# A change to a kernel

A Trainium2 kernel in raw Bass. Each change is traced through the code before it is run; then its result is given, and at the end why.

## The inputs

From the reference program:

~~~python
kernel_name = 'mk_flamingo_gated_d2_seqx_r4_d9bf8c'
~~~

The reference program's inputs, by name, type and shape:

~~~text
x: float32 [8, 512, 256]
ctx_1024: float32 [8, 512, 256]
mask_BxSxS2_ik0: int32 [8, 512, 512]
g_xattn: float32 [2]
g_ffn: float32 [2]
L0_xattn_Wq: float32 [256, 256]
L0_xattn_bq: float32 [256]
L0_xattn_Wk: float32 [256, 256]
L0_xattn_bk: float32 [256]
L0_xattn_Wv: float32 [256, 256]
L0_xattn_bv: float32 [256]
L0_xattn_Wo: float32 [256, 256]
L0_xattn_bo: float32 [256]
L0_ffn_w1: float32 [1024, 256]
L0_ffn_b1: float32 [1024]
L0_ffn_w2: float32 [256, 1024]
L0_ffn_b2: float32 [256]
L1_xattn_Wq: float32 [256, 256]
L1_xattn_bq: float32 [256]
L1_xattn_Wk: float32 [256, 256]
L1_xattn_bk: float32 [256]
L1_xattn_Wv: float32 [256, 256]
L1_xattn_bv: float32 [256]
L1_xattn_qn_scale: float32 [256]
L1_xattn_qn_bias: float32 [256]
L1_xattn_kn_scale: float32 [256]
L1_xattn_kn_bias: float32 [256]
L1_xattn_vn_scale: float32 [256]
L1_xattn_vn_bias: float32 [256]
L1_xattn_Wo: float32 [256, 256]
L1_xattn_bo: float32 [256]
L1_ffn_gate_w: float32 [256, 8]
L1_ffn_gate_b: float32 [8]
L1_ffn_w1: float32 [8, 256, 1024]
L1_ffn_w3: float32 [8, 256, 1024]
L1_ffn_w2: float32 [8, 1024, 256]
~~~

## The kernel

This version passes the check below. Parts that the changes do not touch are left out, as marked.

~~~python
# ... lines 1 to 5 stand in the diff
F32R = mybir.dt.float32r
I32, U32 = mybir.dt.int32, mybir.dt.uint32
ALU, ACT, AX = mybir.AluOpType, mybir.ActivationFunctionType, mybir.AxisListType
P = 128
BATCH, SEQ, D = 8, 512, 256
T = BATCH * SEQ
NT = T // P
TPB = SEQ // P
KC = D // P
H, DH = 16, D // 16
FF = 1024
FC = FF // P
NE, TOPK = 8, 2
BLK = 256
NBLK = T * TOPK // BLK + NE - 1
ROWS = NBLK * BLK
BT = BLK // P
WIDE = D + 2
# ... lines 24 to 26 left out
class Steps:
    def __init__(self, eng, sem):
        self.eng, self.sem, self.base, self.n = eng, sem, 0, 0
    def start(self, base):
        self.base, self.n = base, 0
    def done(self, ins):
        self.n += 1
        ins.then_inc(self.sem, 1)
    def wait(self):
        self.eng.wait_ge(self.sem, self.base + self.n)
def bcast_rows(vector_ap, n):
    return vector_ap.rearrange("(a n) -> a n", a=1).broadcast_to([P, n])
def row(vector_ap):
    return vector_ap.rearrange("(a n) -> a n", a=1)
QK_A, QK_B, FOLD = 6, 5, 4
QK_OWN = DH - QK_A - QK_B
PV_OWN = 7
# ... lines 44 to 50 stand in the diff
        sb = lambda n, s, d=F32: ctx.enter_context(nc.sbuf_tensor("a_" + n, s, d))
        sem = lambda n: ctx.enter_context(nc.semaphore("a_" + n))
        two = lambda n, s, d=F32: [sb(f"{n}{p}", s, d) for p in range(2)]
        wq = sb("wq", [P, KC, D])
        wkv = sb("wkv", [P, KC, 2 * D])
        wo = sb("wo", [P, KC, D])
        bias_row = sb("bias_row", [1, 4 * D])
# ... lines 58 to 63 stand in the diff
        shift = sb("shift", [P, NT])
        cT = two("cT", [P, KC, P])
        xn = two("xn", [P, D])
        xnT = sb("xnT", [P, KC, P])
# ... lines 68 to 80 left out
        on = two("on", [P, D])
# ... lines 82 to 96 left out
        ps = ctx.enter_context(nc.psum_tensor("a_ps", [P, 8, 512], F32))
        ps_T, ps_s, ps_q, ps_y = (ps[:, n, 0:D] for n in range(4))
        ps_kv, ps_x, ps_h = (ps[:, n, :] for n in range(4, 7))
        ps_o, ps_e = ps[:, 7, 0:D], ps[:, 7, D:D + PV_OWN * H]
        x_in = [sem(f"x_in{n}") for n in range(3)]
        biases_in, w_in, f_in, g_in, z_out = sem("biases_in"), sem("w_in"), sem("f_in"), sem("g_in"), sem("z_out")
        bias_split, consts, tanh_done = sem("bias_split"), sem("consts"), sem("tanh_done")
        stats_done, rstd_done, shift_done = sem("stats_done"), sem("rstd_done"), sem("shift_done")
        c_in, c_used = [sem(f"c_in{p}") for p in range(2)], sem("c_used")
# ... lines 106 to 120 left out
        heads = lambda a, n: a.rearrange("p (i d j) -> p i d j", i=n, d=DH)
# ... lines 122 to 133 left out
        def wait(eng, semaphore, count):
            if count > 0:
                eng.wait_ge(semaphore, count)
        block = ctx.enter_context(nc.Block())
        @block.sync
        def _(sp):
            xv = x.rearrange("(t p) d -> p t d", p=P)
            k2 = lambda w: w.rearrange("(c p) n -> p c n", p=P)
            cv = ctxT.rearrange("(c p) t -> p c t", p=P)
# ... lines 143 to 153 left out
            sp.dma_start(wkv[:, :, 0:D], k2(Wk)).then_inc(w_in, 16)
            sp.dma_start(wkv[:, :, D:2 * D], k2(Wv)).then_inc(w_in, 16)
            sp.dma_start(wq[:, :, :], k2(Wq)).then_inc(w_in, 16)
            sp.dma_start(wo[:, :, :], k2(Wo)).then_inc(w_in, 16)
            context(1)
            x_part(1)
            sp.dma_start(w1[:, :, :], k2(w1T)).then_inc(f_in, 16)
            sp.dma_start(w2[:, :, :], k2(w2T)).then_inc(f_in, 16)
            sp.dma_start(b1c[:, :], b1).then_inc(f_in, 16)
            sp.dma_start(b2_row[:, :], row(b2)).then_inc(f_in, 16)
            x_part(2)
            for t in range(2, NT):
                context(t)
                if t == TPB:
                    sp.wait_ge(consts, 7)
                    reps = ROWS // P // PER_ZERO
# ... lines 170 to 176 stand in the diff
            pool.dma_start(gl[:, 2:4], bcast_rows(g_ffn, 2)).then_inc(g_in, 16)
            pool.memset(ident_f[:, :], 0.0).then_inc(consts, 1)
            pool.memset(ones3[:, :], 1.0).then_inc(consts, 1)
            pool.memset(half[:, :], -0.5).then_inc(consts, 1)
            pool.wait_ge(consts, 3)
            pool.affine_select(out=ident_f[:, :], in_=ident_f[:, :], compare_op=ALU.not_equal, fill=1.0,
                               base=0, pattern=[[-1, P]], channel_multiplier=1).then_inc(consts, 1)
            pool.memset(ones_h[:, :], 1.0).then_inc(consts, 1)
            pool.memset(blank[:, :, 0:D + 1], 0.0).then_inc(consts, 1)
            pool.memset(blank[:, :, D + 1:WIDE].bitcast(I32), T).then_inc(consts, 1)
            def x_deviations(n):
                tiles = span(PARTS_OF_X[n])
                pool.wait_ge(stats_done, n + 1)
                pool.tensor_tensor(mu_rs[:, 1, tiles], eps_t[:, tiles], half[:, tiles], ALU.pow).then_inc(rstd_done, 1)
                pool.wait_ge(rstd_done, n + 1)
                pool.tensor_tensor(shift[:, tiles], shift[:, tiles], mu_rs[:, 1, tiles], ALU.mult).then_inc(shift_done, 1)
# ... lines 193 to 407 left out
        def _(dve):
            steps = Steps(dve, chain)
            def x_stats(n):
                tiles = PARTS_OF_X[n]
                dve.wait_ge(x_in[n], 16)
                for t in tiles:
                    steps.done(tile_stats(dve, X, stats, t))
                steps.wait()
                for t in tiles:
                    steps.done(dve.bn_aggr(mu_rs[:, :, t], stats[:, t, :]))
# ... lines 418 to 433 stand in the diff
                                             keys(k_sb[t % 2][:, 0:QK_OWN * H], QK_OWN), ALU.mult))
                steps.wait()
                wait(dve, s_ps, t - 1)
                dve.tensor_reduce(own_s[t % 2][:, :], own_qk[:, :].rearrange("p (n d) -> p n d", d=QK_OWN), AX.X, ALU.add)\
                    .then_inc(own_made, 1)
            def largest(t):
# ... lines 440 to 443 left out
                dve.tensor_tensor(sm[:, :].rearrange("p (i j) -> p i j", i=H), s3, wide(mx), ALU.subtract).then_inc(s_ready, 1)
# ... lines 445 to 462 left out
            def update(t):
                dve.wait_ge(y_ps, t + 1)
                dve.scalar_tensor_tensor(out=X[:, t, :], in0=ps_y, scalar=tg[:, 0:1], in1=X[:, t, :],
                                         op0=ALU.mult, op1=ALU.add).then_inc(y_used, 1)
                dve.wait_ge(y_used, t + 1)
                steps.done(tile_stats(dve, X, stats, t))
            def f_update(t):
                dve.wait_ge(f_out, t + 1)
                dve.tensor_tensor(X[:, t, :], ps_y, X[:, t, :], ALU.add).then_inc(f_used, 1)
                dve.wait_ge(f_used, t + 1)
                tile_stats(dve, X, stats, t)
            def f_layernorm(b):
# ... lines 475 to 478 left out
                steps.done(dve.tensor_scalar(shift[:, pair], mu_rs[:, 0, pair], -1.0, None, ALU.mult))
                dve.tensor_scalar(eps_t[:, pair], mu_rs[:, 1, pair], 1e-5, None, ALU.add).then_inc(f_stats, 1)
            def f_low(b):
                dve.wait_ge(x_high, b + 1)
# ... lines 483 to 489 stand in the diff
                if block_of(t, 4) is not None:
                    f_low(block_of(t, 4))
# ... lines 492 to 505 left out
                if t == -2:
                    x_stats(2)
# ... lines 508 to 513 stand in the diff
    return X[:, t, :]
def col(mu_rs, k, t):
    return mu_rs[:, k, t:t + 1] if isinstance(t, int) else mu_rs[:, k, bass.ds(t, 1)]
# ... lines 517 to 521 left out
def layernorm_stats(dve, steps, stats, mu_rs, var_eps, eps, stats_done, tiles):
# ... lines 523 to 525 left out
    dve.tensor_scalar_add(var_eps[:, span(tiles)], mu_rs[:, 1, span(tiles)], eps).then_inc(stats_done, 1)
# ... lines 527 to 532 left out
PARTS = 6
HROWS = PARTS * DH
MROWS = 2
# ... lines 536 to 551 stand in the diff
    return [n for n in range(NT) if split_of(n) == unit]
def group_at(unit):
    return unit // 4 if unit % 4 == 0 and 0 <= unit < NUNITS else None
def maxima_at(unit):
# ... lines 556 to 562 stand in the diff
def bank_m_events(unit):
    early, late = [], []
    if group_at(unit - 5) is not None:
# ... lines 566 to 568 left out
    if group_at(unit + 2) is not None:
        early.append(("rows", group_at(unit + 2)))
    b, u = divmod(unit, UNITS)
    if 1 <= b <= BATCH and u in (3, 4):
# ... lines 573 to 579 stand in the diff
        sem = lambda n: ctx.enter_context(nc.semaphore("x_" + n))
        two = lambda n, s, d=F32: [sb(f"{n}{p}", s, d) for p in range(2)]
        pair = lambda n: [sem(n + "0"), sem(n + "1")]
        QS = two("QS", [HROWS + MROWS, H, SEQ], BF16)
        KS = two("KS", [HROWS + MROWS, H, SEQ], BF16)
# ... lines 585 to 610 stand in the diff
        mx = two("mx", [P, 4, TPB])
        mp = two("mp", [P, TPB, MROWS, 4], BF16)
        rows = sb("rows", [MROWS * 4, SEQ], BF16)
# ... lines 614 to 616 left out
        OTn = sb("OTn", [P, GROUPS, SEQ])
        ones_k = OTn[:, 0, 0:D].bitcast(BF16)
        cT = lambda n: (parts[1][n - 2][:, 0, :, 0:2 * P].bitcast(F32) if 2 <= n < EARLY else cT_two[n % 2][:, :, :])
# ... lines 620 to 636 stand in the diff
        mq_in, mk_in = sem("mq_in"), sem("mk_in")
        q_masked, k_masked = sem("q_masked"), sem("k_masked")
        kv_ps, kv_var, kv_shift, kv_used = (sem(n) for n in ("kv_ps", "kv_var", "kv_shift", "kv_used"))
        xn_done, xT_ps, xT_sb = sem("xn_done"), sem("xT_ps"), sem("xT_sb")
# ... lines 641 to 647 stand in the diff
        st_ready, exp_done, pv_done, o_sb = sem("st_ready"), sem("exp_done"), sem("pv_done"), sem("o_sb")
        UNITS_RUN = range(FIRST_UNIT, LAST_UNIT)
        m_use, m_freed, m_before = {}, {}, {}
        last = None
        for unit in UNITS_RUN:
# ... lines 653 to 655 left out
                    if e[0] in ("spread", "output"):
                        m_freed[e] = len(m_freed) + 2
# ... lines 658 to 663 stand in the diff
            k2 = lambda w: w.rearrange("(c p) n -> p c n", p=P)
            cv = ctxT.rearrange("(c p) t -> p c t", p=P)
            def context(n):
# ... lines 667 to 711 stand in the diff
                sp.dma_start(wo[at, :, :], wo4[j // 2, j % 2]).then_inc(wo_in, 16)
                sp.dma_start(v_scale[at, :], v_s[j]).then_inc(wo_in, 16)
                sp.dma_start(v_shift[at, :], v_b[j]).then_inc(wo_in, 16)
            sp.dma_start(o_row, row(bo)).then_inc(wo_in, 16)
            for unit in UNITS_RUN:
                for n in tiles_at(unit + 4):
# ... lines 718 to 734 stand in the diff
                        keep_part(b, 0)
                    if spread_of(b) == unit:
                        keep_part(b, 1)
# ... lines 738 to 763 stand in the diff
                pool.tensor_tensor(mu_rs[:, 1, tiles], var_eps[:, tiles], half[:, tiles], ALU.pow).then_inc(rstd_done, 1)
            def kv_deviations(n):
# ... lines 766 to 769 left out
                pool.tensor_tensor(nm3[p][:, 1:3], nm3[p][:, 1:3], rs3[p][:, 1:3], ALU.mult).then_inc(kv_shift, 1)
            def q_deviations(n):
# ... lines 772 to 775 left out
                pool.tensor_tensor(nm3[p][:, 0:1], nm3[p][:, 0:1], rs3[p][:, 0:1], ALU.mult).then_inc(q_shift, 1)
            def part_at(n, k):
                b, j = divmod(n, TPB)
                return parts[b % 2][k][:, :, :, j * P:(j + 1) * P].rearrange("p k c n -> p (k c) n")
# ... lines 780 to 806 stand in the diff
                    q_deviations(n)
                if unit == FIRST_UNIT + 4:
# ... lines 809 to 812 left out
                for b, j in k_masks:
                    mask_of_k(b, j)
# ... lines 815 to 821 stand in the diff
                    mm = pe.matmul(bank_of(n), cT(n)[:, c, :], wkv[:, c, :], start=(c == 0), stop=False)
                mm.then_inc(c_used, 1)
                pe.matmul(bank_of(n), ones3[:, :], bias3[:, 1:3, :].rearrange("p k n -> p (k n)"), start=False, stop=True).then_inc(kv_ps, 1)
# ... lines 825 to 830 left out
            def project_q(n):
# ... lines 832 to 835 left out
                pe.matmul(out, ones3[:, :], bias3[:, 0, :], start=False, stop=True).then_inc(q_ps, 1)
            def turn_qk(n):
                pe.wait_ge(q_used, n + 1)
                for k in range(2):
                    for c in range(KC):
                        at = 2 * k + c
                        mm = pe.transpose(bank_of(n)[:, at * P:(at + 1) * P], t_qk(n)[:, k, c * P:(c + 1) * P], ident_f[:, :])
                mm.then_inc(turned, 1)
# ... lines 844 to 850 stand in the diff
                          start=True, stop=True).then_inc(s1_ps, 1)
            def scores(unit, k):
                b, u = divmod(unit, UNITS)
                g, kc = divmod(u, TPB)
                e, h = 4 * unit + k, 4 * g + k
                if unit == 0 and k == 0:
                    pe.wait_ge(full_done, EARLY)
                if u == 0 and k == 0:
                    pe.wait_ge(k_masked, TPB * (b + 1))
                if kc == 0 and k == 0:
                    pe.wait_ge(rows_in, 16 * MROWS * (GROUPS * b + g + 1))
# ... lines 862 to 877 left out
            def bank_m(event):
# ... lines 879 to 904 left out
                else:
                    q = n % TPB
                    for g in range(GROUPS):
# ... lines 908 to 923 stand in the diff
                            turn_qk(n)
                    for m in islice(maxima, 1):
# ... lines 926 to 932 left out
                for n in tiles_at(unit):
                    project_kv(n)
# ... lines 935 to 946 stand in the diff
            def copy_xT(n):
                act.wait_ge(xT_ps, n + 1)
                act.activation(xnT(n), bank_of(n)[:, 0:D], ACT.Copy).then_inc(xT_sb, 1)
            def normalise_kv(n):
# ... lines 951 to 954 left out
                if n > EARLY:
                    act.wait_ge(turned, n)
                act.activation(t_qk(n)[:, 1, :], bank_of(n)[:, 0:D], ACT.Identity, bias=nm[:, 1:2], scale=rs[:, 1:2])
                if b > 2:
                    act.wait_ge(pv_done, UNITS * (b - 2))
                act.activation(V[b % 3][:, j, :, 0:DH].rearrange("p (e c) d -> p c e d", c=2), by_head(bank_of(n)[:, D:2 * D]),
                               ACT.Identity, bias=nm[:, 2:3], scale=rs[:, 2:3]).then_inc(kv_used, 1)
# ... lines 962 to 965 left out
            def part_at(n, k):
                b, j = divmod(n, TPB)
# ... lines 968 to 985 stand in the diff
                if k == 0:
                    wait(act, pv_done, unit - 1)
                act.activation(PT[unit % 2][:, k, :], ps_st[e % 3], ACT.Exp, scale=DH ** -0.5).then_inc(exp_done, 1)
            def copy_o(g):
# ... lines 990 to 992 left out
                act.activation(OT[:, :], ps_o, ACT.Copy).then_inc(o_sb, 1)
            def copy_rows(g):
# ... lines 995 to 1009 stand in the diff
                            middle_part(n)
                    if k == 1:
                        for n in tiles_at(unit - 2):
                            copy_xT(n)
                    if k == 2:
# ... lines 1015 to 1021 stand in the diff
                        if group_at(unit + 2) is not None:
                            copy_rows(group_at(unit + 2))
                        if group_at(unit - 4) is not None:
# ... lines 1025 to 1032 stand in the diff
            def split_bias(whole, remainder, part):
                steps.done(dve.tensor_copy(part(0), whole))
                steps.wait()
                steps.done(dve.tensor_tensor(remainder, whole, part(0), ALU.subtract))
                steps.wait()
# ... lines 1038 to 1043 stand in the diff
                                  ALU.subtract, ALU.mult).then_inc(xn_done, 1)
            def kv_stats(n):
                p = n % 4
# ... lines 1047 to 1054 left out
                dve.tensor_scalar(ve3[p][:, 1:3], mv3[p][:, 1:3, 1], 1e-6, None, ALU.add).then_inc(kv_var, 1)
# ... lines 1056 to 1076 left out
            def split_maxima(g):
# ... lines 1078 to 1083 left out
                dve.scalar_tensor_tensor(out=m[:, :, 1, :], in0=largest, scalar=-1.0, in1=m[:, :, 0, :],
                                         op0=ALU.mult, op1=ALU.subtract).then_inc(max_split, 1)
# ... lines 1086 to 1091 left out
            def divide(g):
                use = m_use["spread", g]
                dve.wait_ge(m_ready, use + 1)
                dve.tensor_tensor(OTn[:, g % GROUPS, :], OT[:, :], ps_m, ALU.mult).then_inc(m_free, 1)
            def output(t):
                use = m_use["output", t]
                dve.wait_ge(m_ready, use + 1)
                dve.scalar_tensor_tensor(out=tile_of(X, t), in0=ps_m[:, 0:D], scalar=tg[:, 1:2], in1=tile_of(X, t),
                                         op0=ALU.mult, op1=ALU.add).then_inc(m_free, 1)
# ... lines 1101 to 1108 stand in the diff
                early, late = bank_m_events(unit)
                if group_at(unit + 2) is not None:
                    split_maxima(group_at(unit + 2))
# ... lines 1112 to 1126 left out
                for what, n in late:
                    if what == "sums":
                        invert_sums(n)
                    elif what == "spread":
# ... lines 1131 to 1137 stand in the diff
                    dve.wait_ge(o_bias, 1)
                    steps.done(dve.tensor_tensor(o_row, o_row, ps_m[0:1, 0:D], ALU.add))
# ... lines 1140 to 1142 left out
                    for g in range(GROUPS):
                        dve.tensor_scalar(wo[:, g, :], wo[:, g, :], v_scale[:, g:g + 1], None, ALU.mult).then_inc(wo_scaled, 1)
def experts(nc, M1, X, tg, ident_f, stats, mu_rs, xs, out):
    gate_w, gate_b, w1, w3, w2 = M1
    with ExitStack() as ctx:
        sb = lambda n, s, d=F32: ctx.enter_context(nc.sbuf_tensor("m_" + n, s, d))
        sem = lambda n: ctx.enter_context(nc.semaphore("m_" + n))
        two = lambda n, s, d=F32: [sb(f"{n}{p}", s, d) for p in range(2)]
# ... lines 1151 to 1154 left out
        ps = ctx.enter_context(nc.psum_tensor("m_ps", [P, 8, 512], F32))
# ... lines 1156 to 1161 left out
        hi_done, lo_done = [sem(f"hi_done{n}") for n in range(3)], [sem(f"lo_done{n}") for n in range(3)]
# ... lines 1163 to 1175 left out
        def low_part(eng, j, p, n):
            eng.wait_ge(hi_done[n], j + 1)
            eng.tensor_tensor(w_lo[p][n][:, :, :], raw[n][:, :, :], w_hi[p][n][:, :, :].bitcast(F32), ALU.subtract)\
                .then_inc(lo_done[n], 1)
        rows = out.rearrange("b s d -> (b s) d")
        with ExitStack() as route:
            sb = lambda n, s, d=F32: route.enter_context(nc.sbuf_tensor("r_" + n, s, d))
            sem_ = lambda n: route.enter_context(nc.semaphore("r_" + n))
# ... lines 1184 to 1198 left out
            full = lambda n, d=F32: sb(n, [P, NT, NE], d)
# ... lines 1200 to 1214 left out
            w_in, consts, iotas = sem_("w_in"), sem_("consts"), sem_("iotas")
# ... lines 1216 to 1234 left out
            def _(pool):
# ... lines 1236 to 1241 left out
                pool.affine_select(out=before_b[:, :], in_=ones_b[:, :], compare_op=ALU.is_gt, fill=0.0,
                                   base=0, pattern=[[1, P]], channel_multiplier=-1).then_inc(consts, 1)
# ... lines 1244 to 1384 left out
        with ExitStack() as run:
            sb = lambda n, s, d=F32: run.enter_context(nc.sbuf_tensor("e_" + n, s, d))
            sem_ = lambda n: run.enter_context(nc.semaphore("e_" + n))
            two = lambda n, s, d=F32: [sb(f"{n}{p}", s, d) for p in range(2)]
# ... lines 1389 to 1589 left out
def layers(nc, x, ctxT, mask, maskT, g_xattn, g_ffn, L0, F0, L1, M1, out):
    kept = nc.dram_tensor("parts", (2, 3, 2, H // 2, DH, 2 * SEQ), BF16, kind="Internal").ap()
    xs = nc.dram_tensor("expert_in", (ROWS, WIDE), F32, kind="Internal").ap()
    with ExitStack() as ctx:
        sb = lambda n, s, d=F32: ctx.enter_context(nc.sbuf_tensor(n, s, d))
        X = sb("X", [P, NT, D])
        tg = sb("tanh_g", [P, 4])
# ... lines 1597 to 1604 stand in the diff
    import concourse.bacc as bacc
    from concourse.bass_utils import run_bass_kernel_spmd
    nc = bacc.Bacc("TRN2", target_bir_lowering=False, num_devices=1)
    arrays = {}
    def dram(name, a):
        a = np.ascontiguousarray(a)
        arrays[f"in_{name}_dram"] = a
        return nc.dram_tensor(f"in_{name}_dram", a.shape, mybir.dt.from_np(a.dtype), kind="ExternalInput").ap()
# ... lines 1613 to 1640 left out
~~~

## The check

Each version is built for the chip and then run in the instruction-level simulator with its race detector on. The run must end, and the outputs must be finite and agree with the reference within bounds. A version can fail by a data race, a semaphore race, a deadlock, NaN or inf, wrong values, a read of memory that it has not written, or a refusal by the build. The simulator fills memory that was never written with NaN and refuses most reads of bytes that still belong to an earlier tile.

## Change 1, to the kernel above

~~~diff
--- before.py
+++ after.py
@@ -1,5 +1,6 @@
 import concourse.bass as bass
 from concourse import mybir
+from collections import namedtuple
 from contextlib import ExitStack
 from itertools import islice
 F32, BF16, F16, F8 = mybir.dt.float32, mybir.dt.bfloat16, mybir.dt.float16, mybir.dt.float8e4
@@ -44,7 +45,8 @@
 PV_POOL = H - PV_OWN
 PAIR = 2 * P
 NPAIR = FC // 2
-def first_layer(nc, x, ctxT, g_xattn, g_ffn, W, F0, X, tg, ident_f, stats, mu_rs, xs_dram):
+Ahead = namedtuple("Ahead", "wq wkv cT scale4 shift4 mask_q mask_k bias3 loaded bias3_in")
+def first_layer(nc, x, ctxT, mask, maskT, g_xattn, g_ffn, W, F0, L1, X, tg, ident_f, stats, mu_rs, xs_dram, ahead):
     Wq, bq, Wk, bk, Wv, bv, Wo, bo = W
     w1T, b1, w2T, b2 = F0
     with ExitStack() as ctx:
@@ -58,6 +60,8 @@
         bias_rest = sb("bias_rest", [1, 4 * D])
         bias_parts = sb("bias_parts", [1, 3, 4 * D], BF16)
         bias3 = sb("bias3", [3, 4 * D], BF16)
+        next_row, next_rest = sb("next_row", [1, 3 * D]), sb("next_rest", [1, 3 * D])
+        next_parts = sb("next_parts", [1, 3, 3 * D], BF16)
         ones3 = sb("ones3", [3, P], BF16)
         eps_t = sb("eps", [P, NT])
         half = sb("half", [P, NT])
@@ -170,7 +174,24 @@
                     sp.dma_start(xs_dram.rearrange("(p r) d -> p (r d)", p=P).rearrange("p (k n) -> p k n", k=reps),
                                  blank[:, :, :].rearrange("p r d -> p (r d)").unsqueeze(1)
                                  .broadcast_to([P, reps, PER_ZERO * WIDE])).then_inc(z_out, 16)
+                if t == TPB + 1:
+                    for n, b in enumerate((L1[1], L1[3], L1[5])):
+                        sp.dma_start(next_row[:, n * D:(n + 1) * D], row(b)).then_inc(biases_in, 16)
+            for n in range(2):
+                sp.dma_start(ahead.cT[n][:, :, :], cv[:, :, n * P:(n + 1) * P]).then_inc(ahead.loaded, 16)
+            sp.dma_start(ahead.wkv[:, :, 0:D], k2(L1[2])).then_inc(ahead.loaded, 16)
+            sp.dma_start(ahead.wkv[:, :, D:2 * D], k2(L1[4])).then_inc(ahead.loaded, 16)
+            sp.dma_start(ahead.wq[:, :, :], k2(L1[0])).then_inc(ahead.loaded, 16)
+            sp.dma_start(ahead.scale4[:, :], L1[6]).then_inc(ahead.loaded, 16)
+            sp.dma_start(ahead.shift4[:, :], L1[7]).then_inc(ahead.loaded, 16)
+            sp.dma_start(ahead.mask_q[:, :], mask[0, 0:P, :]).then_inc(ahead.loaded, 16)
+            sp.dma_start(ahead.mask_k[:, :], maskT[0, 0:P, :]).then_inc(ahead.loaded, 16)
+            sp.wait_ge(bias_split, 2)
+            for n in range(3):
+                sp.dma_start(ahead.bias3[n:n + 1, :, :].rearrange("p k n -> p (k n)"), next_parts[:, n, :]).then_inc(ahead.bias3_in, 16)
             sp.wait_ge(z_out, 16)
+            sp.wait_ge(ahead.loaded, AHEAD)
+            sp.wait_ge(ahead.bias3_in, 3 * 16)
         @block.gpsimd
         def _(pool):
             pool.dma_start(gl[:, 0:2], bcast_rows(g_xattn, 2)).then_inc(g_in, 16)
@@ -418,16 +439,16 @@
                 steps.wait()
                 steps.done(dve.tensor_scalar(shift[:, span(tiles)], mu_rs[:, 0, span(tiles)], -1.0, None, ALU.mult))
                 dve.tensor_scalar(eps_t[:, span(tiles)], mu_rs[:, 1, span(tiles)], 1e-5, None, ALU.add).then_inc(stats_done, 1)
-            def split_biases():
-                dve.wait_ge(biases_in, 4 * 16)
-                part = lambda n: bias_parts[:, n, :]
-                steps.done(dve.tensor_copy(part(0), bias_row[:, :]))
-                steps.wait()
-                steps.done(dve.tensor_tensor(bias_rest[:, :], bias_row[:, :], part(0), ALU.subtract))
-                steps.wait()
-                steps.done(dve.tensor_copy(part(1), bias_rest[:, :]))
-                steps.wait()
-                dve.tensor_tensor(part(2), bias_rest[:, :], part(1), ALU.subtract).then_inc(bias_split, 1)
+            def split_biases(n_in, whole, remainder, parts):
+                dve.wait_ge(biases_in, n_in * 16)
+                part = lambda n: parts[:, n, :]
+                steps.done(dve.tensor_copy(part(0), whole[:, :]))
+                steps.wait()
+                steps.done(dve.tensor_tensor(remainder[:, :], whole[:, :], part(0), ALU.subtract))
+                steps.wait()
+                steps.done(dve.tensor_copy(part(1), remainder[:, :]))
+                steps.wait()
+                dve.tensor_tensor(part(2), remainder[:, :], part(1), ALU.subtract).then_inc(bias_split, 1)
             def own_scores(t):
                 dve.wait_ge(q_copied, t + 1)
                 steps.done(dve.tensor_tensor(own_qk[:, :].rearrange("p (i j d) -> p d i j", i=H, j=H), queries(ps_q[:, 0:QK_OWN * H], QK_OWN),
@@ -483,7 +504,7 @@
                 dve.tensor_tensor(x_lo[:, :, :].rearrange("p c n -> p (c n)"), ps_x,
                                   x_hi[:, :, :].bitcast(F32).rearrange("p c n -> p (c n)"), ALU.subtract).then_inc(x_low, 1)
             x_stats(0)
-            split_biases()
+            split_biases(4, bias_row, bias_rest, bias_parts)
             x_stats(1)
             dve.wait_ge(tanh_done, 1)
             for t in ROUNDS:
@@ -508,6 +529,8 @@
                 if t == -1:
                     dve.wait_ge(w1_high, 1)
                     dve.tensor_tensor(w1_lo[:, :, :], w1[:, :, :], w1_hi[:, :, :].bitcast(F32), ALU.subtract).then_inc(w1_low, 1)
+                if t == NT + 1:
+                    split_biases(7, next_row, next_rest, next_parts)
                 if within(t - 6):
                     f_update(t - 6)
 def tile_of(X, t):
@@ -536,16 +559,17 @@
 GROUPS = H // 4
 VW = DH + 1
 UNITS = GROUPS * TPB
+AHEAD = 9 * 16
 NUNITS = BATCH * UNITS
 EARLY = TPB
 Q_PARTS, K_PARTS = (0, 0, 1, 1, 0, 2), (0, 1, 0, 1, 2, 0)
-FIRST_UNIT, LAST_UNIT = -18, NUNITS + 5
+FIRST_UNIT, LAST_UNIT = -22, NUNITS + 5
 def start_of(n):
-    return FIRST_UNIT if n < EARLY else 4 * n - 30
+    return FIRST_UNIT if n < EARLY else 4 * n - 34 if n < EARLY + 3 else 4 * n - 30
 def split_of(n):
-    return FIRST_UNIT + 4 + n if n < EARLY else start_of(n) + 4
+    return start_of(n) + 4
 def spread_of(b):
-    return split_of(TPB * b + TPB - 1) + 3
+    return split_of(TPB * b + TPB - 1) + (3 if b else 1)
 def tiles_at(unit):
     return [n for n in range(NT) if start_of(n) == unit]
 def splits_at(unit):
@@ -556,7 +580,7 @@
     first = 4 * (unit + 6)
     return [m for m in range(first, first + 4) if 0 <= m < BATCH * H * TPB]
 def masks_at(unit):
-    q_at = lambda b, j: max(FIRST_UNIT, UNITS * (b - 1) - 6 + 4 * j)
+    q_at = lambda b, j: max(FIRST_UNIT + 3, UNITS * (b - 1) - 6 + 4 * j)
     k_at = lambda b, j: UNITS * (b - 1) + 4 * j
     every = [(b, j) for b in range(BATCH) for j in range(TPB)]
     return [e for e in every if q_at(*e) == unit], [e for e in every if k_at(*e) == unit]
@@ -573,7 +597,7 @@
         early.append(("output", TPB * (b - 1) + 2 * (u - 3)))
         late.append(("output", TPB * (b - 1) + 2 * (u - 3) + 1))
     return early, late
-def cross_attention(nc, ctxT, mask, maskT, L1, X, tg, ident_f, stats, mu_rs, kept):
+def cross_attention(nc, ctxT, mask, maskT, L1, X, tg, ident_f, stats, mu_rs, kept, ahead):
     Wq, bq, Wk, bk, Wv, bv, qk_s, qk_b, v_s, v_b, Wo, bo = L1
     with ExitStack() as ctx:
         sb = lambda n, s, d=F32: ctx.enter_context(nc.sbuf_tensor("x_" + n, s, d))
@@ -585,26 +609,22 @@
         V = [sb(f"V{p}", [P, TPB, H, VW]) for p in range(3)]
         bias_q = two("bias_q", [P, TPB, SEQ], BF16)
         bias_k = two("bias_k", [P, TPB, SEQ], BF16)
-        mask_q, mask_k = sb("mask_q", [P, SEQ], I32), sb("mask_k", [P, SEQ], I32)
-        wq = sb("wq", [P, KC, D])
-        wkv = sb("wkv", [P, KC, 2 * D])
+        mask_q, mask_k, wq, wkv, cT_two, bias3 = ahead.mask_q, ahead.mask_k, ahead.wq, ahead.wkv, ahead.cT, ahead.bias3
+        scale4, shift4 = ahead.scale4, ahead.shift4
         wo = sb("wo", [P, GROUPS, D])
-        bias3 = sb("bias3", [3, 3, D], BF16)
         bias3_o = sb("bias3_o", [3, D], BF16)
         ones3 = sb("ones3", [3, P], BF16)
         ident_b = sb("ident_b", [P, P], BF16)
         pick = sb("pick", [P, 4])
-        scale4, shift4 = sb("scale4", [P, 4]), sb("shift4", [P, 4])
         v_scale, v_shift = sb("v_scale", [P, GROUPS]), sb("v_shift", [P, GROUPS])
         var_eps, half = sb("eps", [P, NT]), sb("half", [P, NT])
-        cT_two = two("cT", [P, KC, P])
         x_one, t_one = sb("xn", [P, D]), sb("t", [P, 2, D])
         stats3 = [sb(f"stats3{p}", [P, 3, 6]) for p in range(4)]
         mv3 = [sb(f"mv3{p}", [P, 3, 2]) for p in range(4)]
         ve3 = [sb(f"ve3{p}", [P, 3]) for p in range(4)]
         rs3 = [sb(f"rs3{p}", [P, 3]) for p in range(4)]
         nm3 = [sb(f"nm3{p}", [P, 3]) for p in range(4)]
-        full, rest = sb("full", [P, 4, P]), sb("rest", [P, 4, P])
+        full_one, rest_one = sb("full", [P, 4, P]), sb("rest", [P, 4, P])
         parts = [[sb(f"part{k}{p}", [P, 2, 2, SEQ], BF16) for k in range(3)] for p in range(2)]
         PT = two("PT", [P, 4, SEQ])
         dump = sb("dump", [P, SEQ], BF16)
@@ -620,17 +640,16 @@
         xn = lambda n: PT[1][:, n, D:2 * D] if n < EARLY else x_one[:, :]
         xnT = lambda n: PT[1][:, n, 0:D] if n < EARLY else x_one[:, :]
         t_qk = lambda n: PT[0][:, n, :].rearrange("p (k d) -> p k d", k=2) if n < EARLY else t_one[:, :, :]
-        bias_row, bias_rest = QS[1][0:1, 0:3, :].bitcast(F32), QS[1][0:1, 3:6, :].bitcast(F32)
-        bias_part = lambda n: QS[1][0:1, 6 + 3 * n:9 + 3 * n, 0:D]
+        full = lambda n: PT[1][:, n, :].rearrange("p (k n) -> p k n", k=4) if n < EARLY else full_one[:, :, :]
+        rest = lambda n: PT[0][:, n, :].rearrange("p (k n) -> p k n", k=4) if n < EARLY else rest_one[:, :, :]
         o_row, o_rest = KS[1][0:1, 0, :].bitcast(F32), KS[1][0:1, 1, :].bitcast(F32)
         o_part = lambda n: KS[1][0:1, 2 + n, 0:D]
         ps = ctx.enter_context(nc.psum_tensor("x_ps", [P, 8, 512], F32))
         ps_st = [ps[:, n, :] for n in range(3)]
         ps_o, ps_m, ps_max, ps_p = ps[:, 3, :], ps[:, 4, :], [ps[:, 5, :], ps[:, 6, :]], ps[:, 7, :]
         bank_of = lambda n: ps_st[n - 1] if 0 < n < EARLY else ps_p
-        biases_in, bias_split, bias3_in = sem("biases_in"), sem("bias_split"), sem("bias3_in")
-        o_bias = sem("o_bias")
-        w_in, wo_in = sem("w_in"), sem("wo_in")
+        bias_split, bias3_in = sem("bias_split"), sem("bias3_in")
+        o_bias, wo_in = sem("o_bias"), sem("wo_in")
         consts, consts_v, wo_scaled = (sem(n) for n in ("consts", "consts_v", "wo_scaled"))
         chain, pool_chain, stats_done, rstd_done = sem("chain"), sem("pool_chain"), sem("stats_done"), sem("rstd_done")
         c_in, c_used = pair("c_in"), sem("c_used")
@@ -641,7 +660,7 @@
         q_ps, q_var, q_shift, q_used = (sem(n) for n in ("q_ps", "q_var", "q_shift", "q_used"))
         turned, full_done, hi_done, rest_done, mid_done, lo_done = (sem(n) for n in (
             "turned", "full_done", "hi_done", "rest_done", "mid_done", "lo_done"))
-        spread_in, hi_out, rest_out = sem("spread_in"), sem("hi_out"), sem("rest_out")
+        first_in, spread_in, hi_out, rest_out = sem("first_in"), sem("spread_in"), sem("hi_out"), sem("rest_out")
         s1_ps, s1_used = sem("s1_ps"), sem("s1_used")
         max_split, rows_sb, rows_in = sem("max_split"), sem("rows_sb"), sem("rows_in")
         m_ready, m_free, inverted = sem("m_ready"), sem("m_free"), sem("inverted")
@@ -658,6 +677,7 @@
         def wait(eng, semaphore, count):
             if count > 0:
                 eng.wait_ge(semaphore, count)
+        CONSTS = 12
         block = ctx.enter_context(nc.Block())
         @block.sync
         def _(sp):
@@ -667,45 +687,30 @@
                 wait(sp, c_used, n - 1 if n >= EARLY + 2 else n - 3)
                 sp.dma_start(cT(n), cv[:, :, n * P:(n + 1) * P]).then_inc(c_in[n % 2], 16)
             def load_mask_q(b, j):
-                wait(sp, q_masked, TPB * b + j)
+                sp.wait_ge(q_masked, TPB * b + j)
                 sp.dma_start(mask_q[:, :], mask[b, j * P:(j + 1) * P, :]).then_inc(mq_in, 16)
             def load_mask_k(b, j):
-                wait(sp, k_masked, TPB * b + j)
+                sp.wait_ge(k_masked, TPB * b + j)
                 sp.dma_start(mask_k[:, :], maskT[b, j * P:(j + 1) * P, :]).then_inc(mk_in, 16)
             def keep_part(b, part):
                 sp.wait_ge((hi_done, mid_done, lo_done)[part], TPB * (b + 1))
                 wait(sp, spread_in, 16 * 2 * PARTS * (b - 1))
                 sp.dma_start(kept[b % 2, part].rearrange("k e d n -> (e d) k n"),
                              parts[b % 2][part][:, :, :, :].rearrange("p k c n -> p k (c n)")).then_inc(rest_out if part else hi_out, 16)
-            def spread_part(b, part):
+            def spread_part(b, part, pairs, landed):
                 sp.wait_ge(*((rest_out, 32 * (b + 1)) if part else (hi_out, 16 * (b + 1))))
                 for k, (stack, order) in enumerate(((QS, Q_PARTS), (KS, K_PARTS))):
                     for slot in range(PARTS):
                         if order[slot] == part:
-                            sp.dma_start(stack[b % 2][slot * DH:(slot + 1) * DH, :, :].rearrange("d (e c) n -> d e (c n)", c=2),
-                                         kept[b % 2, part, k].rearrange("e d n -> d e n")).then_inc(spread_in, 16)
-            def place_rows(g):
-                b = g // GROUPS
-                sp.wait_ge(rows_sb, g + 1)
-                heads = slice(4 * (g % GROUPS), 4 * (g % GROUPS) + 4)
-                for r in range(MROWS):
-                    sp.dma_start(QS[b % 2][HROWS + r:HROWS + r + 1, heads, :], rows[4 * r:4 * r + 4, :]).then_inc(rows_in, 16)
-            for n, v in enumerate((bq, bk, bv)):
-                sp.dma_start(bias_row[:, n, :], row(v)).then_inc(biases_in, 16)
-            for n in range(EARLY):
+                            to = stack[b % 2][slot * DH:(slot + 1) * DH, :, :].rearrange("d (e c) n -> d e (c n)", c=2)
+                            sp.dma_start(to[:, pairs, :], kept[b % 2, part, k].rearrange("e d n -> d e n")[:, pairs, :]).then_inc(landed, 16)
+            for n in range(2, EARLY):
                 context(n)
-            sp.dma_start(wkv[:, :, 0:D], k2(Wk)).then_inc(w_in, 16)
-            sp.dma_start(wkv[:, :, D:2 * D], k2(Wv)).then_inc(w_in, 16)
-            sp.dma_start(wq[:, :, :], k2(Wq)).then_inc(w_in, 16)
-            sp.dma_start(scale4[:, :], qk_s).then_inc(w_in, 16)
-            sp.dma_start(shift4[:, :], qk_b).then_inc(w_in, 16)
-            load_mask_q(0, 0)
-            load_mask_k(0, 0)
             sp.wait_ge(consts_v, 2)
             for p in range(2):
                 sp.dma_start(KS[p][HROWS:HROWS + MROWS, :, :],
                              ones_k[HROWS:HROWS + MROWS, :].unsqueeze(1).broadcast_to([MROWS, H, SEQ])).then_inc(wo_in, 16)
-            sp.wait_ge(consts, 3)
+            sp.wait_ge(consts, CONSTS)
             wo4 = Wo.rearrange("(c g k d) n -> k c d g n", c=2, k=2, d=DH)
             for j in range(4):
                 at = slice(32 * j, 32 * j + DH)
@@ -718,17 +723,14 @@
                     if n >= EARLY:
                         context(n)
                 q_masks, k_masks = masks_at(unit + 2)
-                if unit == FIRST_UNIT:
-                    load_mask_q(0, 1)
                 for b, j in q_masks:
-                    load_mask_q(b, j)
+                    if b or j:
+                        load_mask_q(b, j)
                 for b, j in k_masks:
                     if b or j:
                         load_mask_k(b, j)
-                if group_at(unit + 2) is not None:
-                    place_rows(group_at(unit + 2))
                 if unit == -6:
-                    sp.wait_ge(bias_split, 2)
+                    sp.wait_ge(bias_split, 1)
                     sp.dma_start(bias3_o[:, :], KS[1][0:1, 2:5, 0:D]).then_inc(bias3_in, 16)
                 for b in range(BATCH):
                     if spread_of(b) == unit + 1:
@@ -738,26 +740,31 @@
                         keep_part(b, 2)
                         wait(sp, st_ready, UNITS * 4 * (b - 1))
                         if b == 1:
-                            sp.wait_ge(bias3_in, 4 * 16)
+                            sp.wait_ge(bias3_in, 16)
                         for part in range(3):
-                            spread_part(b, part)
+                            spread_part(b, part, slice(0, 2) if b == 0 else slice(0, H // 2), spread_in if b else first_in)
+                        if b == 0:
+                            for part in range(3):
+                                spread_part(0, part, slice(2, H // 2), spread_in)
         @block.gpsimd
         def _(pool):
             steps = Steps(pool, pool_chain)
-            pool.memset(wo[:, :, :], 0.0).then_inc(consts, 1)
-            pool.memset(v_scale[:, :], 0.0).then_inc(consts, 1)
-            pool.memset(v_shift[:, :], 0.0).then_inc(consts, 1)
+            pool.memset(ones3[:, :], 1.0).then_inc(consts, 1)
             pool.memset(half[:, :], -0.5).then_inc(consts, 1)
-            pool.memset(ones3[:, :], 1.0).then_inc(consts, 1)
-            pool.memset(ident_b[:, :], 0.0).then_inc(consts, 1)
-            pool.memset(pick[:, :], 0.0).then_inc(consts, 1)
-            for p in range(3):
-                pool.memset(V[p][:, :, :, DH:VW], 1.0).then_inc(consts, 1)
-            pool.wait_ge(consts, 7)
-            pool.affine_select(out=ident_b[:, :], in_=ident_b[:, :], compare_op=ALU.not_equal, fill=1.0,
-                               base=0, pattern=[[-1, P]], channel_multiplier=1).then_inc(consts, 1)
-            pool.affine_select(out=pick[:, :], in_=pick[:, :], compare_op=ALU.not_equal, fill=1.0,
-                               base=-DH, pattern=[[-32, 4]], channel_multiplier=1).then_inc(consts, 1)
+            pool.wait_ge(consts, 2)
+            def constants():
+                pool.memset(ident_b[:, :], 0.0).then_inc(consts, 1)
+                pool.memset(pick[:, :], 0.0).then_inc(consts, 1)
+                pool.memset(v_scale[:, :], 0.0).then_inc(consts, 1)
+                pool.memset(v_shift[:, :], 0.0).then_inc(consts, 1)
+                pool.memset(wo[:, :, :], 0.0).then_inc(consts, 1)
+                for p in range(3):
+                    pool.memset(V[p][:, :, :, DH:VW], 1.0).then_inc(consts, 1)
+                pool.wait_ge(consts, 4)
+                pool.affine_select(out=ident_b[:, :], in_=ident_b[:, :], compare_op=ALU.not_equal, fill=1.0,
+                                   base=0, pattern=[[-1, P]], channel_multiplier=1).then_inc(consts, 1)
+                pool.affine_select(out=pick[:, :], in_=pick[:, :], compare_op=ALU.not_equal, fill=1.0,
+                                   base=-DH, pattern=[[-32, 4]], channel_multiplier=1).then_inc(consts, 1)
             def x_deviations(n):
                 tiles = span((FIRST, OTHERS)[n])
                 pool.wait_ge(stats_done, n + 1)
@@ -780,27 +787,30 @@
             def remainder(n):
                 pool.wait_ge(hi_done, n + 1)
                 wait(pool, lo_done, n)
-                pool.tensor_tensor(rest[:, :, :], full[:, :, :], part_at(n, 0), ALU.subtract).then_inc(rest_done, 1)
+                pool.tensor_tensor(rest(n), full(n), part_at(n, 0), ALU.subtract).then_inc(rest_done, 1)
             def low_part(n):
                 pool.wait_ge(mid_done, n + 1)
                 wait(pool, spread_in, 16 * 2 * PARTS * (n // TPB - 1))
-                pool.tensor_tensor(part_at(n, 2), rest[:, :, :], part_at(n, 1), ALU.subtract).then_inc(lo_done, 1)
+                pool.tensor_tensor(part_at(n, 2), rest(n), part_at(n, 1), ALU.subtract).then_inc(lo_done, 1)
             def mask_of_q(b, j):
                 n = TPB * b + j
-                pool.wait_ge(mq_in, 16 * (n + 1))
+                pool.wait_ge(*((mq_in, 16 * n) if n else (ahead.loaded, AHEAD)))
                 wait(pool, s1_used, H * TPB * (b - 1))
                 pool.tensor_scalar(bias_q[b % 2][:, j, :], mask_q[:, :], 0.0, NEG, ALU.is_equal, ALU.mult).then_inc(q_masked, 1)
             def mask_of_k(b, j):
                 n = TPB * b + j
-                pool.wait_ge(mk_in, 16 * (n + 1))
+                pool.wait_ge(*((mk_in, 16 * n) if n else (ahead.loaded, AHEAD)))
                 wait(pool, st_ready, UNITS * 4 * (b - 1))
                 pool.tensor_scalar(bias_k[b % 2][:, j, :], mask_k[:, :], 0.0, NEG, ALU.is_equal, ALU.mult).then_inc(k_masked, 1)
             x_deviations(0)
+            constants()
             for unit in UNITS_RUN:
                 for n in splits_at(unit - 2):
-                    low_part(n)
+                    if n >= EARLY:
+                        low_part(n)
                 for n in splits_at(unit - 1):
-                    remainder(n)
+                    if n >= EARLY:
+                        remainder(n)
                 for n in tiles_at(unit - 1):
                     kv_deviations(n)
                 for n in tiles_at(unit - 3):
@@ -815,7 +825,7 @@
         @block.tensor
         def _(pe):
             def project_kv(n):
-                pe.wait_ge(c_in[n % 2], 16 * max(2, n // 2 + 1))
+                wait(pe, c_in[n % 2], 16 * (n // 2))
                 if n >= EARLY:
                     pe.wait_ge(full_done, n if n > EARLY else 1)
                 for c in range(KC):
@@ -844,7 +854,9 @@
             def scores_for_maximum(m):
                 b, i = divmod(m, H * TPB)
                 h, q = divmod(i, TPB)
-                if i == 0:
+                if m == 0:
+                    pe.wait_ge(first_in, 16 * 2 * PARTS)
+                elif i == 0 or m == 16:
                     pe.wait_ge(spread_in, 16 * 2 * PARTS * (b + 1))
                 wait(pe, s1_used, m - 1)
                 pe.matmul(ps_max[m % 2], QS[b % 2][0:HROWS, h, q * P:(q + 1) * P], KS[b % 2][0:HROWS, h, :],
@@ -908,16 +920,16 @@
                         pe.matmul(ps_m[:, 0:D], OTn[:, g, q * P:(q + 1) * P], wo[:, g, :], start=(g == 0), stop=False)
                     mm = pe.matmul(ps_m[:, 0:D], ones3[:, :], bias3_o[:, :], start=False, stop=True)
                 mm.then_inc(m_ready, 1)
-            pe.wait_ge(w_in, 5 * 16)
-            pe.wait_ge(bias3_in, 3 * 16)
-            pe.wait_ge(consts, 12)
+            pe.wait_ge(ahead.loaded, AHEAD)
+            pe.wait_ge(ahead.bias3_in, 3 * 16)
+            pe.wait_ge(consts, 1)
             for unit in UNITS_RUN:
                 maxima = iter(maxima_at(unit))
                 early, late = bank_m_events(unit)
                 for k in range(4):
                     if 0 <= unit < NUNITS:
                         scores(unit, k)
-                    if k == 1:
+                    if k == (1 if unit >= 0 else 0):
                         for n in tiles_at(unit - 2):
                             turn_x(n)
                         for n in tiles_at(unit - 4):
@@ -935,12 +947,13 @@
                 for e in late:
                     bank_m(e)
                 if unit == -8:
+                    pe.wait_ge(consts, CONSTS)
                     pe.wait_ge(wo_in, 15 * 16)
                     for g in range(GROUPS):
                         mm = pe.matmul(ps_m[0:1, 0:D], v_shift[:, g:g + 1], wo[:, g, :], start=(g == 0), stop=(g == GROUPS - 1))
                     mm.then_inc(o_bias, 1)
                 if unit == 0:
-                    pe.wait_ge(bias3_in, 4 * 16)
+                    pe.wait_ge(bias3_in, 16)
                     pe.wait_ge(wo_scaled, GROUPS)
         @block.scalar
         def _(act):
@@ -968,18 +981,19 @@
                 return parts[b % 2][k][:, :, :, j * P:(j + 1) * P].rearrange("p k c n -> p (k c) n")
             def scale_and_shift(n):
                 act.wait_ge(turned, n + 1)
-                wait(act, rest_done, n)
+                if n > EARLY:
+                    act.wait_ge(rest_done, n)
                 for k in range(4):
-                    a = act.activation(full[:, k, :], bank_of(n)[:, k * P:(k + 1) * P], ACT.Identity,
+                    a = act.activation(full(n)[:, k, :], bank_of(n)[:, k * P:(k + 1) * P], ACT.Identity,
                                        bias=shift4[:, k:k + 1], scale=scale4[:, k:k + 1])
                 a.then_inc(full_done, 1)
             def high_part(n):
                 act.wait_ge(full_done, n + 1)
                 wait(act, spread_in, 16 * 2 * PARTS * (n // TPB - 1))
-                act.activation(part_at(n, 0), full[:, :, :], ACT.Copy).then_inc(hi_done, 1)
+                act.activation(part_at(n, 0), full(n), ACT.Copy).then_inc(hi_done, 1)
             def middle_part(n):
                 act.wait_ge(rest_done, n + 1)
-                act.activation(part_at(n, 1), rest[:, :, :], ACT.Copy).then_inc(mid_done, 1)
+                act.activation(part_at(n, 1), rest(n), ACT.Copy).then_inc(mid_done, 1)
             def exp(unit, k):
                 e = 4 * unit + k
                 act.wait_ge(st_ready, e + 1)
@@ -995,15 +1009,20 @@
                 act.wait_ge(m_ready, m_use["rows", g] + 1)
                 wait(act, rows_in, 16 * MROWS * g)
                 act.activation(rows[:, :], ps_m.bitcast(BF16)[0:MROWS * 4, 0:SEQ], ACT.Copy).then_inc(rows_sb, 1)
-            act.wait_ge(bias_split, 1)
-            for n in range(3):
-                act.dma_start(bias3[n:n + 1, :, :], bias_part(n)).then_inc(bias3_in, 16)
-            act.wait_ge(w_in, 5 * 16)
+            def place_rows(g):
+                b = g // GROUPS
+                act.wait_ge(rows_sb, g + 1)
+                heads = slice(4 * (g % GROUPS), 4 * (g % GROUPS) + 4)
+                for r in range(MROWS):
+                    act.dma_start(QS[b % 2][HROWS + r:HROWS + r + 1, heads, :], rows[4 * r:4 * r + 4, :]).then_inc(rows_in, 16)
+            act.wait_ge(ahead.loaded, AHEAD)
             for unit in UNITS_RUN:
                 for k in range(4):
                     if 0 <= unit < NUNITS:
                         exp(unit, k)
                     if k == 0:
+                        if group_at(unit + 1) is not None:
+                            place_rows(group_at(unit + 1))
                         for n in splits_at(unit - 1):
                             high_part(n)
                         for n in splits_at(unit - 2):
@@ -1015,7 +1034,8 @@
                         for n in tiles_at(unit - 3):
                             normalise_q(n)
                         for n in splits_at(unit):
-                            scale_and_shift(n)
+                            if n >= EARLY:
+                                scale_and_shift(n)
                     if k == 3:
                         for n in tiles_at(unit - 1):
                             normalise_kv(n)
@@ -1025,8 +1045,6 @@
                             copy_o(group_at(unit - 4))
         @block.vector
         def _(dve):
-            dve.memset(ps_o, 0.0).then_inc(consts_v, 1)
-            dve.memset(ones_k[HROWS:HROWS + MROWS, :], 1.0).then_inc(consts_v, 1)
             steps = Steps(dve, chain)
             def x_stats(n):
                 layernorm_stats(dve, steps, stats, mu_rs, var_eps, 1e-5, stats_done, (FIRST, OTHERS)[n])
@@ -1038,6 +1056,20 @@
                 steps.done(dve.tensor_copy(part(1), remainder))
                 steps.wait()
                 dve.tensor_tensor(part(2), remainder, part(1), ALU.subtract).then_inc(bias_split, 1)
+            def part_at(n, k):
+                return parts[0][k][:, :, :, n * P:(n + 1) * P].rearrange("p k c n -> p (k c) n")
+            def scale_and_shift(n):
+                dve.wait_ge(turned, n + 1)
+                for k in range(4):
+                    d = dve.tensor_scalar(full(n)[:, k, :], bank_of(n)[:, k * P:(k + 1) * P], scale4[:, k:k + 1], shift4[:, k:k + 1],
+                                          ALU.mult, ALU.add)
+                d.then_inc(full_done, 1)
+            def remainder(n):
+                dve.wait_ge(hi_done, n + 1)
+                dve.tensor_tensor(rest(n), full(n), part_at(n, 0), ALU.subtract).then_inc(rest_done, 1)
+            def low_part(n):
+                dve.wait_ge(mid_done, n + 1)
+                dve.tensor_tensor(part_at(n, 2), rest(n), part_at(n, 1), ALU.subtract).then_inc(lo_done, 1)
             def normalise(n):
                 wait(dve, q_ps, n if n > EARLY else 0)
                 dve.tensor_scalar(xn(n), tile_of(X, n), col(mu_rs, 0, n), col(mu_rs, 1, n),
@@ -1101,8 +1133,8 @@
                 dve.wait_ge(m_free, m_freed["output", t])
                 tile_stats(dve, X, stats, t)
             x_stats(0)
-            dve.wait_ge(biases_in, 3 * 16)
-            split_bias(bias_row, bias_rest, bias_part)
+            dve.memset(ps_o, 0.0).then_inc(consts_v, 1)
+            dve.memset(ones_k[HROWS:HROWS + MROWS, :], 1.0).then_inc(consts_v, 1)
             dve.wait_ge(rstd_done, 1)
             for unit in UNITS_RUN:
                 maxima = iter(maxima_at(unit))
@@ -1131,7 +1163,17 @@
                         divide(n)
                     elif what == "output":
                         output(n)
-                if unit == FIRST_UNIT + 3:
+                if unit == FIRST_UNIT + 4:
+                    dve.wait_ge(ahead.loaded, AHEAD)
+                    for n in range(EARLY):
+                        scale_and_shift(n)
+                        if n > 1:
+                            remainder(n - 2)
+                    for n in range(EARLY - 2, EARLY):
+                        remainder(n)
+                        low_part(n - 2)
+                    for n in range(EARLY - 2, EARLY):
+                        low_part(n)
                     x_stats(1)
                     dve.wait_ge(rstd_done, 2)
                 if unit == -8:
@@ -1597,8 +1639,12 @@
         ident_f = sb("ident_f", [P, P])
         stats = sb("stats", [P, NT, 6])
         mu_rs = sb("mu_rs", [P, 2, NT])
-        first_layer(nc, x, ctxT, g_xattn, g_ffn, L0, F0, X, tg, ident_f, stats, mu_rs, xs)
-        cross_attention(nc, ctxT, mask, maskT, L1, X, tg, ident_f, stats, mu_rs, kept)
+        ahead = Ahead(sb("next_wq", [P, KC, D]), sb("next_wkv", [P, KC, 2 * D]), [sb(f"next_cT{p}", [P, KC, P]) for p in range(2)],
+                      sb("next_scale", [P, 4]), sb("next_shift", [P, 4]), sb("next_mask_q", [P, SEQ], I32),
+                      sb("next_mask_k", [P, SEQ], I32), sb("next_bias3", [3, 3, D], BF16),
+                      ctx.enter_context(nc.semaphore("next_loaded")), ctx.enter_context(nc.semaphore("next_bias3_in")))
+        first_layer(nc, x, ctxT, mask, maskT, g_xattn, g_ffn, L0, F0, L1, X, tg, ident_f, stats, mu_rs, xs, ahead)
+        cross_attention(nc, ctxT, mask, maskT, L1, X, tg, ident_f, stats, mu_rs, kept, ahead)
         experts(nc, M1, X, tg, ident_f, stats, mu_rs, xs, out)
 def kernel(**inputs):
     import numpy as np
~~~

### Trace

1. Hunks in order.
- `Ahead` tuple; `first_layer` gains `next_row`, `next_rest`, `next_parts`.
- First layer's sync queue: three bias loads on `biases_in`, nine loads on `ahead.loaded`, three copies on `ahead.bias3_in`.
- `split_biases` takes arguments; its second call is at `t == NT + 1`.
- Schedule: `FIRST_UNIT` -18 to -22; `start_of`, `split_of`, `spread_of` and `masks_at` move.
- Cross attention: weights, masks, `cT_two` and `bias3` come from `ahead`; early `full`/`rest` live in `PT`.
- Sync: contexts 0 and 1 dropped, masks (0,0) dropped, spreads split into `first_in` and `spread_in`, `place_rows` moved to ACT.
- Pool: constants reordered; early remainder and low part removed.
- PE: new `c_in`, `first_in`, `consts` waits; early turns at k = 0.
- ACT: early `scale_and_shift` removed.
- DVE: block at `FIRST_UNIT + 4` does scale, remainder and low part for tiles 0 to 3.
- `layers` allocates `ahead`.

2. Counts of the preload. The `ahead.loaded` DMAs are cT 2, wkv 2, wq 1, scale and shift 2, masks 2: nine, so `AHEAD = 9 * 16` matches. `biases_in` reaches 7 * 16 = 112, as `split_biases(7, ...)` waits. Rows L1[1], L1[3], L1[5] are bq, bk, bv by the unpacking of `L1`. `next_parts[:, n, :]` has 768 elements and so has `bias3[n:n+1]`. Can the second split be skipped? `f_update(t - 6)` needs rounds through NT + 5, so NT + 1 occurs, and `bias_split` reaches 2. Sync waits for both `ahead` totals before the block ends.

3. Space. `ahead` takes 2048 + 4096 + 2048 + 16 + 16 + 2048 + 2048 + 1536 = 13856 bytes of columns, now also live in `experts`. The totals of the first and last layers cannot be formed from the printed lines. Cross attention only exchanges the same buffers.

4. Constants. Pool increments `consts` by 2, then 2 + 2 + 1 + 3 memsets make 10, and two `affine_select` make 12. `CONSTS = 12` agrees. PE needs only `ones3` at first and waits for 1, the first memset. Its later users wait for 12 at unit -8.

5. Schedule in numbers. UNITS = 16. `start_of`: tiles 0 to 3 at -22, tile 4 at 16 - 34 = -18, tile 5 at -14, tile 6 at -10, tile 7 at -2. `split_of`: tiles 0 to 3 at -18, tile 4 at -14. So tile 4 is projected in the same unit, -18, in which the early tiles are split.

6. Is `c_in` still unambiguous? `context(2)` puts 16 on `c_in[0]`, and `project_kv(2)` waits for `16 * (2 // 2)` = 16. `context(4)` is issued at sync unit -22, since `tiles_at(-18)` is [4], and first waits `c_used` >= 4 - 3 = 1. That increment comes from `project_kv(0)`, whose `c_in` count is now 0 and waits for nothing. Earlier `16 * max(2, n // 2 + 1)` made even tile 0 wait for both loads. Sync has other waits in between (`consts_v`, `consts`), but none is on `c_in`. So both DMAs can be open on `c_in[0]` while PE waits for 16; the Trainium skill's DMA page warns that two DMAs in flight on one semaphore can fill each other's count. This is a possible semaphore race. Timing tends to hide it: sync first waits for all twelve constants, then issues the `wo` loads. Tiles 3 and 5 have the same counts on `c_in[1]`, though `context(5)` also stands behind the wait on `q_masked` in `load_mask_q(0, 1)`.

7. The DVE block at unit -18. Its order is scale 0, 1, 2, remainder 0, scale 3, remainder 1, remainder 2, low part 0, remainder 3, low part 1, low parts 2 and 3. Remainders need `hi_done`, which ACT gives at unit -17, k = 0 (`splits_at(unit - 1)`). ACT can get there, as `high_part` needs only `full_done`, so remainders 0, 1 and 2 complete.

8. Low part 0 executes `dve.wait_ge(mid_done, n + 1)`, that is 1. Who raises it? ACT's `middle_part(0)` sits in `for n in splits_at(unit - 2)`, so at unit -16, k = 0. Before that ACT must finish unit -17, including k = 3: `for n in tiles_at(unit - 1): normalise_kv(n)`, where `tiles_at(-18)` is [4]. So ACT must normalise tile 4 before it can make `mid_done`.

9. What does `normalise_kv(4)` need? It reads `nm[:, 1:2]` and `rs[:, 1:2]`, which Pool makes in `kv_deviations(4)` at unit -17 from `ve3`, which DVE's `kv_stats(4)` writes with `kv_var`. The wait lines are left out, but the values are a true dependency through these three engines. The DVE call site of `kv_stats` is left out too, so both placements are tried.
 - After the block (unit -17 or later): DVE is held in low part 0 on `mid_done`. ACT is held on tile 4's statistics, which DVE has yet to compute. This is a cycle.
 - Before the block (unit -18): DVE needs tile 4's projection in `bank_of(4)` = `ps_p`. PE's `project_kv(4)` first runs `pe.wait_ge(full_done, ... 1)`. The first `full_done` now comes from DVE's own block, later in the same unit. This is a cycle too.

10. Can another engine break it? Pool's early `remainder` and `low_part` are skipped by `if n >= EARLY`; ACT's early `scale_and_shift` is skipped likewise. Only DVE raises `full_done` for the early tiles and only ACT raises `mid_done`. In the previous version ACT made `full_done` for tile 0 and Pool ran the low parts, so DVE was never held by them. The cycle is real.

11. Remaining places. Masks: `mq_in` at 16 * n counts one load fewer, matched by `if b or j`, and each load waits for the previous `q_masked`. Spreads: 12 DMAs land on `first_in` for head pairs 0 and 1, which are heads 0 to 3; m = 0 to 15 covers exactly those at four query tiles each, and m = 16 waits for `spread_in`. `full` in `PT[1]` overlays early `xn` and `xnT`, whose readers precede `turned`; `rest` in `PT[0]` overlays `t_qk(n)`, which `turn_qk` read before `turned`. The DVE scale reads one PSUM tensor with pointer scalars and writes SBUF, which is legal.

12. Weighing. The `c_in` ambiguity is possible and comes earlier in program order, but timing favours the intended load. The cycle at unit -18 needs no particular timing and follows for either place of `kv_stats(4)`. The forecast is that the run stops with DVE, ACT, Pool and PE waiting around tile 4; a semaphore race report on `c_in` is the second possibility.

Verdict before the run: it deadlocks (chance of passing: 7 in 100).

### Result

The version failed with a semaphore race.

~~~text
SemaphoreRace: SP (I-5372) increments semaphore 170:x_c_in0 from 16 to 32 and is not ordered after PE (I-6393)'s wait for it >= 16, which can be met by SP (I-5352) (incremented it to 16) and also by this update: on hardware the wait may pass after either.
~~~

## Trying a fix

Step 6 found it: SP I-5372 is `context(4)`, raising `x_c_in0` to 32, I-5352 is `context(2)`, and PE I-6393 is the wait in `project_kv(2)`. `context(4)` needs `c_used` 3, `context(5)` 4. Steps 8 to 10 name a cycle behind it; the early middle parts must precede `normalise_kv(4)`.

~~~diff
--- before.py
+++ after.py
@@ -685,5 +685,5 @@
             cv = ctxT.rearrange("(c p) t -> p c t", p=P)
             def context(n):
-                wait(sp, c_used, n - 1 if n >= EARLY + 2 else n - 3)
+                wait(sp, c_used, n - 1 if n >= EARLY else n - 3)
                 sp.dma_start(cT(n), cv[:, :, n * P:(n + 1) * P]).then_inc(c_in[n % 2], 16)
             def load_mask_q(b, j):
@@ -1026,5 +1026,5 @@
                         for n in splits_at(unit - 1):
                             high_part(n)
-                        for n in splits_at(unit - 2):
+                        for n in [n for n in splits_at(unit - 1) if n < EARLY] + [n for n in splits_at(unit - 2) if n >= EARLY]:
                             middle_part(n)
                     if k == 1:
~~~

The third and fourth `c_used` increments follow PE's waits for tiles 2 and 3, so the next load on each semaphore is ordered after them. Projecting those tiles needs nothing that SP issues later. ACT now runs high parts 0 to 3, then middle parts 0 to 3, before tile 4's statistics, and DVE's order feeds each one. Left-out waits and the new `PT` overlays remain the risk; a pass is somewhat likelier than not. Chance of passing: 66 in 100.

The patched version passed the check.

The pass confirms that both hunks together run clean. Neither was run alone, so the ACT hunk is not proven necessary, and the patched version was not run on a chip. The first hunk cures the race: `context(4)` gives up some prefetch, waiting for two more projections. The second only reorders ACT, with the early middle parts one unit sooner; it adds no wait. That they had to move rests partly on left-out lines, the wait lines of `kv_stats(4)`, `kv_deviations(4)` and `normalise_kv(4)`; step 9 tried both places of `kv_stats(4)`.

## Why change 1 failed

The deciding rule, a settled point about waits for at least a count on a semaphore that several loads share: a load's increment that the wait did not count is safe only when it is ordered after the wait or after the increments that the wait counted. Before the change, `16 * max(2, n // 2 + 1)` made `project_kv(0)` wait for 32, so both early loads had landed before `c_used` could reach 1.

On a chip, two DMAs in flight can fill each other's count, so tile 2 could be multiplied before its load has fully landed: unlikely in time, but permitted.

The trace in hindsight. Step 6 reached the cause with the right counts, then weakened it with "Timing tends to hide it", and step 12 ranked it second because "timing favours the intended load". The check asks about order, not about time, and `c_used` >= 1 as PE's only gate gives none for this wait. The race was the surer forecast.

Steps 9 and 10 called the cycle real. The patched version keeps DVE's block and PE's `full_done` wait, so `kv_stats(4)` cannot stand before the block: that branch of step 9 does not arise. The other branch, ACT's `normalise_kv(4)` ahead of `middle_part(0)`, fits the code and was likely a second fault, though no run showed it. The patched version does not have it: the early middle parts run at unit -17, k = 0, before `normalise_kv(4)` at k = 3.

To carry over. When a change lowers a consumer's wait count on a semaphore that several loads share, check that the next load's gate is raised only after the earlier consumer's wait, or only after the increments which that wait counts. If neither that wait nor the increments it counts come before the next load, count it as a semaphore race in this check, however far apart in time the loads are.
